# Second expert pass: producing the per-tile first-layer bias on the Pool and Scalar engines through a four-slot ring

A Trainium2 kernel in raw Bass, reviewed for correctness before it was run.

## The reference

~~~python
import numpy as np
import jax
import jax.numpy as jnp
def _softmax(x, axis=-1):
    return jax.nn.softmax(x, axis=axis)
def _gelu(x):
    return jax.nn.gelu(x, approximate=True)
def _silu(x):
    return jax.nn.silu(x)
def _sigmoid(x):
    return jax.nn.sigmoid(x)
def _layernorm(x, axis=-1, eps=1e-05):
    m = jnp.mean(x, axis=axis, keepdims=True)
    v = jnp.var(x, axis=axis, keepdims=True)
    return (x - m) / jnp.sqrt(v + eps)
def _scatter_add(tgt, idx, src, axis=0):
    return tgt.at[idx].add(src)
def _segment_sum(src, seg, n):
    return jax.ops.segment_sum(src, seg, n)
kernel_name = 'mk_macaron_d1_jaxref_r8_90a7e0'
def setup_inputs(seed: int=0):
    np.random.seed(seed)
    _w = jnp.asarray
    def _L0_attn_setup():
        import jax, jax.numpy as jnp
        import numpy as np
        N_HEAD = 16
        EPS = 1e-05
        ROPE_BASE = 10000.0
        key = jax.random.key(seed)
        ks = jax.random.split(key, 6)
        B, T, C = (2, 256, 128)
        s = 0.02
        return {'x': jax.random.normal(ks[0], (B, T, C), dtype=jnp.float32), 'wq': jax.random.normal(ks[1], (C, C), dtype=jnp.float32) * s, 'wk': jax.random.normal(ks[2], (C, C), dtype=jnp.float32) * s, 'wv': jax.random.normal(ks[3], (C, C), dtype=jnp.float32) * s, 'wproj': jax.random.normal(ks[4], (C, C), dtype=jnp.float32) * s, 'g_rms': jnp.ones((C // N_HEAD,), dtype=jnp.float32)}
    _L0_attn_in = _L0_attn_setup()
    def _L0_ffn_setup():
        import jax, jax.numpy as jnp
        import numpy as np
        D_MODEL, D_FF, N_EXP = (128, 512, 8)
        key = jax.random.key(seed)
        ks = jax.random.split(key, 8)
        s = lambda fan_in: 1.0 / np.sqrt(fan_in)
        x = jax.random.normal(ks[0], (4, 256, D_MODEL), dtype=jnp.float32)
        Wr = jax.random.uniform(ks[1], (N_EXP, D_MODEL), jnp.float32, -s(D_MODEL), s(D_MODEL))
        br = jax.random.uniform(ks[2], (N_EXP,), jnp.float32, -s(D_MODEL), s(D_MODEL))
        W1 = jax.random.uniform(ks[3], (N_EXP, D_FF, D_MODEL), jnp.float32, -s(D_MODEL), s(D_MODEL))
        b1 = jax.random.uniform(ks[4], (N_EXP, D_FF), jnp.float32, -s(D_MODEL), s(D_MODEL))
        W2 = jax.random.uniform(ks[5], (N_EXP, D_MODEL, D_FF), jnp.float32, -s(D_FF), s(D_FF))
        b2 = jax.random.uniform(ks[6], (N_EXP, D_MODEL), jnp.float32, -s(D_FF), s(D_FF))
        return {'x': x, 'Wr': Wr, 'br': br, 'W1': W1, 'b1': b1, 'W2': W2, 'b2': b2}
    _L0_ffn_in = _L0_ffn_setup()
    _d = {'L0_attn_x': _L0_attn_in['x'], 'L0_attn_wq': _L0_attn_in['wq'], 'L0_attn_wk': _L0_attn_in['wk'], 'L0_attn_wv': _L0_attn_in['wv'], 'L0_attn_wproj': _L0_attn_in['wproj'], 'L0_attn_g_rms': _L0_attn_in['g_rms'], 'L0_ffn_Wr': _L0_ffn_in['Wr'], 'L0_ffn_br': _L0_ffn_in['br'], 'L0_ffn_W1': _L0_ffn_in['W1'], 'L0_ffn_b1': _L0_ffn_in['b1'], 'L0_ffn_W2': _L0_ffn_in['W2'], 'L0_ffn_b2': _L0_ffn_in['b2']}
    _x0 = _d['L0_attn_x']
    _d['L0_attn_x'] = jax.random.normal(jax.random.fold_in(jax.random.key(seed), 1), (16, 256, 128), dtype=_x0.dtype)
    del _x0
    return _d
def reference(L0_attn_x, L0_attn_wq, L0_attn_wk, L0_attn_wv, L0_attn_wproj, L0_attn_g_rms, L0_ffn_Wr, L0_ffn_br, L0_ffn_W1, L0_ffn_b1, L0_ffn_W2, L0_ffn_b2):
    def _L0_attn_ref(x, wq, wk, wv, wproj, g_rms):
        import jax, jax.numpy as jnp
        import numpy as np
        N_HEAD = 16
        EPS = 1e-05
        ROPE_BASE = 10000.0
        B, T, C = x.shape
        H = N_HEAD
        hd = C // H
        q = (x @ wq.T).reshape(B, T, H, hd)
        k = (x @ wk.T).reshape(B, T, H, hd)
        v = (x @ wv.T).reshape(B, T, H, hd)
        def rms(t):
            var = jnp.mean(t * t, axis=-1, keepdims=True) + EPS
            return g_rms * (t * jax.lax.rsqrt(var))
        q, k = (rms(q), rms(k))
        inv_freq = 1.0 / ROPE_BASE ** (jnp.arange(0, hd, 2, dtype=jnp.float32) / hd)
        freqs = jnp.outer(jnp.arange(T, dtype=jnp.float32), inv_freq)
        cos = jnp.cos(freqs).astype(jnp.bfloat16).astype(jnp.float32)[None, :, None, :]
        sin = jnp.sin(freqs).astype(jnp.bfloat16).astype(jnp.float32)[None, :, None, :]
        def rope(u):
            d = hd // 2
            u1, u2 = (u[..., :d], u[..., d:])
            return jnp.concatenate([u1 * cos + u2 * sin, -u1 * sin + u2 * cos], axis=-1)
        q, k = (rope(q), rope(k))
        qh = q.transpose(0, 2, 1, 3)
        kh = k.transpose(0, 2, 1, 3)
        vh = v.transpose(0, 2, 1, 3)
        scale = 1.0 / jnp.sqrt(jnp.float32(hd))
        scores = jnp.einsum('bhtd,bhsd->bhts', qh, kh) * scale + 1.0
        attn = jax.nn.softmax(scores, axis=-1)
        y = jnp.einsum('bhts,bhsd->bhtd', attn, vh)
        y = y.transpose(0, 2, 1, 3).reshape(B, T, C)
        return y @ wproj.T
    def _L0_ffn_ref(x, Wr, br, W1, b1, W2, b2):
        import jax, jax.numpy as jnp
        import numpy as np
        D_MODEL, D_FF, N_EXP = (128, 512, 8)
        B, S, D = x.shape
        xf = x.reshape(-1, D)
        logits = xf @ Wr.T + br
        expert_idx = jnp.argmax(logits, axis=-1)
        h = jax.nn.relu(jnp.einsum('td,efd->etf', xf, W1) + b1[:, None, :])
        y = jnp.einsum('etf,edf->etd', h, W2) + b2[:, None, :]
        out = y[expert_idx, jnp.arange(xf.shape[0])]
        return out.reshape(B, S, D)
    x = L0_attn_x
    x = x + 0.5 * _L0_ffn_ref(_layernorm(x, axis=-1), L0_ffn_Wr, L0_ffn_br, L0_ffn_W1, L0_ffn_b1, L0_ffn_W2, L0_ffn_b2)
    x = x + _L0_attn_ref(_layernorm(x, axis=-1), L0_attn_wq, L0_attn_wk, L0_attn_wv, L0_attn_wproj, L0_attn_g_rms)
    x = x + 0.5 * _L0_ffn_ref(_layernorm(x, axis=-1), L0_ffn_Wr, L0_ffn_br, L0_ffn_W1, L0_ffn_b1, L0_ffn_W2, L0_ffn_b2)
    return x
_drawn_inputs = setup_inputs
def setup_inputs(seed=0):
    import zlib
    import numpy as np
    out = dict(_drawn_inputs(seed))
    spreads = {'L0_attn_g_rms': (1.0, 0.6)}
    factors = {'L0_attn_wq': 6.196, 'L0_attn_wk': 8.0, 'L0_attn_wv': 5.443, 'L0_attn_wproj': 5.307}
    for name, (base, spread) in spreads.items():
        noise = np.random.default_rng([zlib.crc32(name.encode()), seed]).standard_normal(out[name].shape)
        drawn = base * np.exp(spread * noise) if base else spread * noise
        out[name] = jnp.asarray(drawn.astype(out[name].dtype))
    for name, factor in factors.items():
        out[name] = (out[name] * factor).astype(out[name].dtype)
    return out
~~~

## The kernel before

This version passed the check below.

Parts that the change does not touch are left out, as marked.

~~~python
import concourse.bass as bass
from concourse import mybir
from contextlib import ExitStack
import numpy as np
P = 128
SEQ_TILES = 2
N_SEQ = 16
N_TILES = N_SEQ * SEQ_TILES
T = SEQ_TILES * P
N_HEAD = 16
HD = P // N_HEAD
N_EXP = 8
D_FF = 512
FC = D_FF // P
EPS = 1e-5
S_TILES = N_TILES + N_EXP - 1
N_PAIR = N_TILES // 2
CH = 4
N_CHUNK = N_TILES // CH
GH = 4
N_GRP = N_HEAD // GH
R_XS = 15
FIRST_XS = 7
R_WS = 3
R_YS = 6
LEAD = 5
SPLIT = 3 * HD
R_QK = 8
R_V = 5
MAX_LEAD = 6
QKT_LEAD = 7
FIRST = -20
GROUPS = (8, 16, N_TILES)
SINGLE, SECOND = GROUPS[0] + N_EXP - 1, GROUPS[1] + N_EXP - 1
TAIL_TILE = S_TILES - 6
RAMP_PE = {22: (-19, -18, -17), 23: (-16,), 24: (-15, -14), 25: (-13,), 26: (-12,), 27: (-11, -10), 29: (-9,), 31: (-8, -7)}
RAMP_ACT = dict(RAMP_PE)
RAMP_DVE = {21: (-20,), 24: (-19, -18, -17, -16), 25: (-15, -14, -13), 27: (-12, -11), 28: (-10,), 29: (-9,), 31: (-8,), 32: (-7,)}
RAMP_POOL = {23: (-20, -19, -18, -17, -16), 25: (-15, -14), 27: (-13, -12), 28: (-11, -10), 32: (-9, -8), 33: (-7,), 34: (-6, -5), 36: (-4,),
             37: (-3,), 38: (-2, -1)}
for RAMP_X in (RAMP_PE, RAMP_ACT, RAMP_DVE):
    RAMP_X.update({t: (t - S_TILES,) for t in range(TAIL_TILE, S_TILES)})
RAMP_END = 0
NORM_TILE = {19: 1, 22: 2, 26: 3}
INVERSE_TILE = {20: 1, 23: 2, 27: 3}
HIGH_TILE = {28: 0, 33: 1}
LOW_TILE = 30
GATHERS = {5: 2, 10: 2, 15: 0, 16: 0, 17: 0}
COPY_TILE = {SINGLE + 2: 0, SECOND + 3: 1}
NMAX_TILE = S_TILES - 4
TABLES_TILE = 12
WP_TURN, WP_ROUTER = SINGLE + 1, SINGLE + 2
EARLY_LOADS = {15: (0, 1), 16: (2,), 17: (3,), 18: (4,), 19: (5,), 20: (6,), 21: (7,), 24: (8,), 26: (9,), 28: (10,), 30: (11,),
               32: (12,), 33: (13,), 34: (14,), 35: (15,)}
N_LOT = 1 + N_CHUNK
ROW = P + 3
ROW_STEP = P + 16
CAP = N_TILES * P + P
R_X2 = 15
ROUTE_LOTS = ((0, 12), (12, 20), (20, 26), (26, 32))
LAST_LOT = len(ROUTE_LOTS) - 1
POOL_NORM_AT = {32: 0, 44: 1, 57: 2}
INVERSE_AT = {34: 0, 46: 1, 58: 2}
POOL_LOGITS_AT = {35: 0, 46: 1, 59: 2}
LARGEST_AT = {38: 0, 50: 1, 59: 2}
TIES_AT = {39: 0, 51: 1, 59: 2}
PICK_AT = {42: 0, 51: 1, 59: 2}
SEEN_AT = {46: 0, 54: 1, 60: 2}
RANK_AT = {47: 0, 55: 1, 61: 2}
POOL_SLOT_AT = {47: 0, 55: 1, 61: 2}
DRAIN_AT = 60
STORE_AT = {48: (0,), 49: (1,), 50: (2,), 51: (3, 4), 52: (5, 6), 53: (7, 8), 54: (9, 10), 55: (11,),
            56: (12, 13), 57: (14, 15), 58: (16, 17), 59: (18, 19),
            62: (20, 21), 63: (22, 23, 24), 64: (25,)}
TABLE_AT, SCALE_AT, MORE_AT = 58, 62, 63
FIRST_FULL = ROUTE_LOTS[1][1] - N_EXP + 1
FULL = ROUTE_LOTS[LAST_LOT - 1][1] - N_EXP + 1
TAIL = 65
FIRST_ROWS = 3
PAUSE = 352
LONG_PAUSE = 480
STORES_BEHIND = 4
LATE_LOADS = 3
TABLES = {FIRST_FULL: 3, FULL: 4}
DRAIN = {1: (65,), 2: (66, 67), 3: (68,)}
FILL_MAXIMA = {58: 6}
FILL_FIRST, FILL_START = (22, 5), 3
LAST = {"norm": 0, "inverse": 5, "rank": 9}
DVE_ROPES = 2
XN_AT = {-20: 0, -16: 1, -10: 2, -8: 3, -2: 4}
GATHER_STEP = [0, 1, 2, 3, 4, 5, 6, 9, 10, 13, 14, 17, 18, 21, 22, 25]
def program(nc, x, wqkvT, wpT, g_rms, wrT, br, w1T, b1, w2T, b2,
            ident, before, ones, expert_rank, tile_start, rope_cos, rope_sin, out):
    F32, F32R, I32, BF16 = mybir.dt.float32, mybir.dt.float32r, mybir.dt.int32, mybir.dt.bfloat16
    ALU, ACT, AX = mybir.AluOpType, mybir.ActivationFunctionType, mybir.AxisListType.X
    ds = bass.ds
    rows = nc.dram_tensor("rows", [N_TILES * P, ROW_STEP], F32).ap()
    slots = nc.dram_tensor("slots", [N_EXP * CAP + P, ROW], F32).ap()
    mid = nc.dram_tensor("mid", [S_TILES * P, P], F32).ap()
    mid_first = nc.dram_tensor("mid_first", [SINGLE * P, P], F32).ap()
    mid_second = nc.dram_tensor("mid_second", [SECOND * P, P], F32).ap()
# ... lines 102 to 104 left out
    with ctx:
        def sb(name, shape, dt=F32):
            return ctx.enter_context(nc.sbuf_tensor(name, shape, dt))
        def pb(name, shape=(P, 512), dt=F32):
            return ctx.enter_context(nc.psum_tensor(name, list(shape), dt))
        def sem(name):
            return ctx.enter_context(nc.semaphore(name))
        XX = sb("XX", [P, N_TILES, ROW_STEP])
        X, Rstd, NegMr, Id = XX[:, :, 0:P], XX[:, :, P], XX[:, :, P + 1], XX[:, :, P + 2].bitcast(I32)
        XN = sb("XN", [P, 2 * SEQ_TILES, P])
        Sent = sb("Sent", [P, ROW])
        W2 = sb("W2", [P, N_EXP * D_FF])
        B2 = sb("B2", [P, N_EXP * P])
        B1rows = sb("B1rows", [N_EXP * FC, P])
        B1T = sb("B1T", [P, N_EXP * FC])
        Wqkv = sb("Wqkv", [P, 3 * P + N_EXP])
        WrC = Wqkv[:, 2 * P:2 * P + N_EXP]
# ... lines 122 to 127 left out
        I = sb("I", [P, P])
# ... lines 129 to 180 left out
        Place = sb("Place", [P, N_TILES, N_EXP])
        Mod = sb("Mod", [P, N_TILES], I32)
        Div = sb("Div", [P, N_TILES], I32)
        ModF = sb("ModF", [P, N_TILES], BF16)
        DivF = sb("DivF", [P, N_TILES], BF16)
        Col = sb("Col", [P, P, 2], BF16)
        Tile = sb("Tile", [P, S_TILES, 2], BF16)
        FromEnd = sb("FromEnd", [P, N_TILES], BF16)
        Row = sb("Row", [P, 1])
        AtCol = sb("AtCol", [P, N_PAIR, P, 2], BF16)
        AtTile = sb("AtTile", [P, N_PAIR, S_TILES, 2], BF16)
        ExpC2 = AtTile[:].rearrange("p b t i -> p (b t i)")[:, 0:S_TILES * 3 * N_EXP].rearrange("p (t x) -> p t x", x=3 * N_EXP)
        Ids = sb("Ids", [P, N_PAIR, 2, S_TILES, 2], BF16)
        TokF = sb("TokF", [P, S_TILES])
        TokI = sb("TokI", [P, S_TILES], I32)
        Xs2 = AtCol[:].rearrange("p b d i -> p (b d i)").bitcast(F32)[:, 0:R_X2 * ROW].rearrange("p (u r) -> p u r", r=ROW)
        Xr = sb("Xr", [P, 2, P])
        Pt = sb("Pt", [P, 2, GH, SEQ_TILES, T])
        Xs = Pt[:].rearrange("p u h c t -> p (u h c t)")[:, 0:R_XS * ROW].rearrange("p (u x) -> p u x", x=ROW)
        XT = Pt[:].rearrange("p u h c t -> p (u h c t)").rearrange("p (c x) -> p c x", c=N_CHUNK)
        XsT = sb("XsT", [P, 2, P])
        Ws = sb("Ws", [P, R_WS, D_FF])
        W1 = sb("W1", [P, N_EXP * D_FF])
        Bs = sb("Bs", [P, 2, FC])
        HsT = sb("HsT", [P, 2, FC, P])
        Ys = sb("Ys", [P, R_YS, P])
        QkRaw = sb("QkRaw", [P, 2, SEQ_TILES, 2 * P + N_EXP])
        Vg = sb("Vg", [P, R_V, SEQ_TILES, N_GRP, GH * 32 + HD + 1])
        Sq = sb("Sq", [P, 2, 2, SEQ_TILES, P])
        LgT = Sq[:].rearrange("p u q t d -> p u (q t d)")
        Ss = sb("Ss", [P, 2, SEQ_TILES * 2 * N_HEAD])
        Rr = sb("Rr", [P, 2, SEQ_TILES * 2 * N_HEAD])
        Rot = sb("Rot", [P, 2, 2, SEQ_TILES, P])
        RotB = sb("RotB", [P, 2, SEQ_TILES, P])
        Rn = sb("Rn", [P, 2, SEQ_TILES * 2 * N_HEAD, HD])
        Zero = sb("Zero", [P, HD])
        Unread = sb("Unread", [P, LONG_PAUSE])
        HL = sb("HL", [P, 2, 2, SEQ_TILES, N_HEAD, 4, HD], F32R)
        QkT = sb("QkT", [P, R_QK, 2, T], F32R)
        Smax = sb("Smax", [P, 2, SEQ_TILES, P])
        NmaxT = sb("NmaxT", [P, 2, T], F32R)
        YuT = sb("YuT", [P, N_GRP, T])
        B2row = YuT[0:1].rearrange("p g t -> p (g t)")
        Rden = sb("Rden", [P, SEQ_TILES * N_HEAD // 2, 2])
        Yn = sb("Yn", [P, SEQ_TILES, P])
        Far, After = Yn[:, 0, :].rearrange("p (j e) -> p j e", e=N_EXP), Yn[:, 1, 0:P // 2].bitcast(BF16)
        YnT = sb("YnT", [P, T])
        NotBefore = YnT[:, 0:P]
        PS = pb("PS", [P, 8, 512])
# ... lines 230 to 286 left out
        xsT_ready = sem("xsT_ready")
        bs_ready = sem("bs_ready")
        xb_ready = sem("xb_ready")
        h_ps = sem("h_ps")
        hA_ready = sem("hA_ready")
        hB_ready = sem("hB_ready")
        y_ps = sem("y_ps")
        y_ready = sem("y_ready")
# ... lines 295 to 323 left out
        N_ALL = N_SEQ * N_GRP
        N_CONST = 20
        END = N_ALL + 5
        EVERY = slice(0, N_TILES)
        LOT_ROWS = [slice(a, b) for a, b in ROUTE_LOTS]
# ... lines 329 to 336 left out
        LOT = [None, slice(0, 2), slice(2, CH)] + [slice(CH * c, CH * c + CH) for c in range(1, N_CHUNK)]
        LN = [slice(0, N_TILES)] + LOT[1:] + [slice(a, b) for a, b in ROUTE_LOTS]
        STATS_AT = {(-3, 1)[c - 2] if c < 4 else 8 * c - 26: c + 2 for c in range(2, N_CHUNK)}
        ROOT_AT = {(-2, 2)[c - 2]: c + 2 for c in range(2, 4)}
        ROOT_BETWEEN = {8 * c - 22: c + 2 for c in range(4, N_CHUNK)}
        POOL_LOTS = 6
        GATHER_AT = {}
# ... lines 344 to 348 left out
        TURN_BANKS, LGT_BANKS, LG_BANKS = (0, 1, 4), (2, 3), (6, 5)
        COL_TILES = N_TILES // 4
        HIGH, LOW = ((0, slice(0, 3, 2)), (1, slice(0, 2))), ((0, 1), (1, 2))
# ... lines 352 to 358 left out
        def in_pairs(m):
            return not group(m + MAX_LEAD)
        def max_bank(m, pair):
            return 2 if m < MAX_LEAD else 2 * ((m + pair) % 2)
        FILLED, EMPTIED = {6: filled6, 7: filled7}, {6: emptied6, 7: emptied7}
# ... lines 364 to 390 left out
        def emptied(*key):
            return EMPTIED[where[key][0]], where[key][1]
        def free(*key):
            return EMPTIED[where[key][0]], where[key][1] - 1
        def qkT_bank(m):
            return 7 if m < QKT_LEAD else max_bank(m - 1, 0)
        def qkT_turned(m):
            return filled("qkT", m) if m < QKT_LEAD else (qkT_ps, m - QKT_LEAD + 1)
        def qkT_copied(m):
            return emptied("qkT", m) if m < QKT_LEAD else (qkT_ready, m - QKT_LEAD + 1)
        def norm_seq(n, ahead=0):
            b = [b for b in range(N_SEQ) if n == N_GRP * b - (11 if b < 3 else 10) - ahead]
            return b[0] if b else -1
        def rank_bank(i):
            return bank_of("rank", i)
        def xt_bank(n):
            return n % 2 if n < SINGLE else 0
        def y_bank(n):
            return 6 + n % 2 if n < SINGLE else 1 if n < S_TILES else (1, 6)[n % 2]
        def tile_expert(k, t):
            return (Exp2I if k and t >= FIRST_FULL else ExpI)[0:1, t:t + 1]
        def h_bank(n):
            return 4 if tail(n) else 2 + 2 * ((n - (n >= S_TILES)) % 2)
        def scattered(t):
            return 16 * (len(range(t % R_X2, S_TILES, R_XS)) + t // R_X2 + 1)
        def relus(n):
            return n - min(max(n - TAIL_TILE, 0), S_TILES - TAIL_TILE)
        def tail(n):
            return TAIL_TILE <= n < S_TILES
        def count(first, n, u):
            return len([t for t in range(first, n + 1) if t % R_YS == u])
        @block.sync
        def _(sp):
            for dst, src in ((I, ident), (Wr, wrT)):
                sp.dma_start(dst[:], src).then_inc(turn_in, 16)
            for c in range(N_CHUNK):
                a, b = c * CH, (c + 1) * CH
                sp.dma_start(X[:, a:b, :], x_tiles[:, a:b, :]).then_inc(x_in[c], 16)
            for dst, src in ((Before, before), (Br, br.partition_broadcast(P)),
                             (Rank, expert_rank), (Start, tile_start.rearrange("a t -> (a t)").partition_broadcast(P))):
                sp.dma_start(dst[:], src).then_inc(route_in, 16)
            sp.dma_start(B1rows[:], b1.rearrange("(r p) -> r p", p=P)).then_inc(b1_in, 16)
            sp.dma_start(B2row, b2.unsqueeze(0)).then_inc(b2_in, 16)
            half = N_EXP * D_FF // 2
            sp.dma_start(W1[:, 0:half], w1T[:, 0:half]).then_inc(w1_in, 16)
            sp.wait_ge(const_done, N_CONST)
            sp.wait_ge(ln_shift, 1)
# ... lines 438 to 483 left out
            def fetch_rows(t, first):
                sp.dma_start(Xs2[:, t % R_X2, :], slots[ds(first, P), :]).then_inc(x2_in[t % R_X2], 16)
            def lot_stored(i):
                sp.wait_ge(lot_out[i], 16 * (ROUTE_LOTS[i][1] - ROUTE_LOTS[i][0]))
# ... lines 488 to 497 left out
            for e in range(N_EXP):
                first = sp.value_load(SentI[0:1, e:e + 1], min_val=0, max_val=N_EXP * CAP - P)
                sp.dma_start(slots[ds(first, P), :], Sent[:]).then_inc(sent_out, 16)
            sp.wait_ge(offs_ready, 3)
            firsts = [first_row(FULL + t) for t in range(FIRST_ROWS)]
# ... lines 503 to 512 left out
        def _(pool):
# ... lines 514 to 659 left out
                nc.gpsimd.tensor_tensor(Lg[:, r], Lg[:, r], Br[:].unsqueeze(1).to_broadcast(shape), ALU.add).then_inc(lg_ready, 1)
            lot_steps = [0]
            def lot_link(ins):
                lot_steps[0] += 1
                ins.then_inc(lot_links, 1)
                pool.wait_ge(lot_links, lot_steps[0])
            def over_experts(into, values, r, op):
                lot_link(nc.gpsimd.tensor_tensor(Half[:, r], values[:, r, 0:4], values[:, r, 4:8], op))
                lot_link(nc.gpsimd.tensor_tensor(Half[:, r, 0:2], Half[:, r, 0:2], Half[:, r, 2:4], op))
                lot_link(nc.gpsimd.tensor_tensor(into[:, r], Half[:, r, 0], Half[:, r, 1], op))
            def lot_slots(i):
                r = LOT_ROWS[i]
                shape = [P, r.stop - r.start, N_EXP]
                pool.wait_ge(*emptied("rank", i))
                lot_link(nc.gpsimd.tensor_tensor(Place[:, r], by_tile(SeenE, r), Base[:].unsqueeze(1).to_broadcast(shape), ALU.add))
                lot_link(nc.gpsimd.tensor_tensor(Place[:, r], Place[:, r], by_tile(HotE, r), ALU.mult))
                over_experts(SlotF, Place, r, ALU.add)
                nc.gpsimd.tensor_copy(SlotI[:, r], SlotF[:, r]).then_inc(lot_ready, 1)
            def first_weights():
                pool.wait_ge(slots_ready, 2)
                for t in range(R_WS):
                    e = pool.value_load(tile_expert(1, t), min_val=0, max_val=N_EXP - 1)
                    nc.gpsimd.tensor_copy(Ws[:, (S_TILES + t) % R_WS, :], W1[:, ds(e * D_FF, D_FF)]).then_inc(ws_ready, 1)
            def step(n):
                if STATS_AT.get(n - 1, 0) >= POOL_LOTS:
                    lot_layernorm(STATS_AT[n - 1])
                if seq(n, 16) >= DVE_ROPES:
                    rope(seq(n, 16), 0)
                if norm_seq(n) > 0:
                    split(norm_seq(n))
                if n in POOL_LOGITS_AT:
                    lot_logits(POOL_LOGITS_AT[n])
                if seq(n, 14) >= DVE_ROPES:
                    rope(seq(n, 14), 1)
                for j in GATHER_AT.get(n, ()):
                    fetch(j)
                if n in POOL_NORM_AT:
                    lot_layernorm(N_LOT + 1 + POOL_NORM_AT[n])
                if n in POOL_SLOT_AT:
                    lot_slots(POOL_SLOT_AT[n])
                if n == DRAIN_AT:
                    first_weights()
                    nc.gpsimd.drain()
                for k, j in enumerate(STORE_AT.get(n, ())):
                    pool.wait_ge(exp_ready, min(2 * n + k, 2 * N_ALL))
                    place([i for i, (a, b) in enumerate(ROUTE_LOTS) if a <= j < b][0], j)
            pool.wait_ge(const_done, N_CONST + 1)
# ... lines 707 to 740 left out
        def _(pe):
# ... lines 742 to 789 left out
            def experts(k):
                K0 = k * S_TILES
                def x_transpose(t):
                    n = K0 + t
                    pe.wait_ge(xr_ready, n + 1)
                    if n >= SINGLE:
# ... lines 796 to 799 left out
                def up(t):
                    n = K0 + t
                    pe.wait_ge(xsT_ready, n + 1)
                    pe.wait_ge(ws_ready, n + 1)
                    if n >= 2:
                        done = n if tail(n) else n - 1
                        pe.wait_ge(hA_ready, done)
                        pe.wait_ge(hB_ready, relus(done))
                    for c in range(FC):
                        last = nc.tensor.matmul(PS[:, h_bank(n) + c // 2, (c % 2) * P:(c % 2 + 1) * P],
                                                Ws[:, n % R_WS, c * P:(c + 1) * P], XsT[:, n % 2, :],
                                                start=True, stop=True)
                    last.then_inc(h_ps, 1)
                def down(t, e):
                    n = K0 + t
                    if n == 0:
                        pe.wait_ge(w2_in, 16 * 2)
                    pe.wait_ge(hA_ready, n + 1)
                    pe.wait_ge(hB_ready, relus(n + 1))
                    if SINGLE <= n < S_TILES:
                        pe.wait_ge(y_ready, n)
                    elif n >= 2:
                        pe.wait_ge(y_ready, n - 1)
                    for c in range(FC):
                        last = nc.tensor.matmul(PS[:, y_bank(n), 0:P], HsT[:, n % 2, c, :],
                                                W2[:, ds(e * D_FF + c * P, P)], start=(c == 0), stop=(c == FC - 1))
                    last.then_inc(y_ps, 1)
                def begin():
# ... lines 828 to 832 left out
                def run():
                    for t in range(1 if k else 0, S_TILES + 1):
# ... lines 835 to 840 left out
                        if k and t == LAST["rank"]:
                            rank(LAST_LOT)
                        if not k and tail(t):
                            max_scores(t - TAIL_TILE, 0)
                        if k:
# ... lines 846 to 849 left out
                        if t >= 1:
                            down(t - 1, e)
                        if not k:
                            if t == WP_TURN:
                                wp_turn()
# ... lines 855 to 884 left out
            def max_scores(m, pair):
# ... lines 886 to 889 left out
                if pair == 0 and m == 0:
                    pe.wait_ge(hA_ready, TAIL_TILE)
                    pe.wait_ge(hB_ready, relus(TAIL_TILE))
                if pair == 1 and group(m - MAX_LEAD):
                    pe.wait_ge(exp_ready, 2 * (m - MAX_LEAD) + 1)
# ... lines 895 to 995 left out
            def step(n):
# ... lines 997 to 1004 left out
                if n == TAIL - 1:
                    pe.wait_ge(exp_ready, 2 * n - 1)
                    begin()
                if n < 0 or not group(n + QKT_LEAD):
                    small(n)
                if n == TAIL - 1:
# ... lines 1011 to 1044 left out
            pe.wait_ge(b1_in, 16)
            nc.tensor.transpose(PS[:, 4, 0:N_EXP * FC], B1rows[:], I[0:N_EXP * FC, 0:N_EXP * FC]).then_inc(b1_ps, 1)
            turn_logits(1)
            pe.wait_ge(b2_in, 16)
# ... lines 1049 to 1065 left out
        def _(act):
            def copy(dst, src):
                return nc.scalar.activation(dst, src, ACT.Copy)
            def inverse_deviation(i):
# ... lines 1070 to 1076 left out
            def chunk_copy(c):
                act.wait_ge(xnT_ps, c + 1)
                copy(XT[:, c, :], PS[:, TURN_BANKS[c % len(TURN_BANKS)], :]).then_inc(xnT_ready, 1)
            def logits_copy(r):
                act.wait_ge(lgT_ps, r + 1)
                copy(LgT[:, r, :], PS[:, LGT_BANKS[r], :]).then_inc(lgT_ready, 1)
            def ids():
                act.wait_ge(at_tile, 1)
                act.wait_ge(const_done, N_CONST)
                nc.scalar.activation(Ids[:, :, 1, :, :], AtTile[:], ACT.Copy, scale=Row[:, 0:1]).then_inc(ids_ready, 1)
            def experts(k):
                K0 = k * S_TILES
                def x_evacuate(t):
                    n = K0 + t
                    act.wait_ge(xsT_ps, n + 1)
                    if n >= 2:
                        act.wait_ge(h_ps, n - 1)
                    copy(XsT[:, n % 2, :], PS[:, xt_bank(n), 0:P]).then_inc(xsT_ready, 1)
                def relu(t):
                    n = K0 + t
                    act.wait_ge(h_ps, n + 1)
                    act.wait_ge(bs_ready, n + 1)
                    if n >= 2:
                        act.wait_ge(y_ps, n - 1)
                    for c in range(FC if tail(n) else 2):
                        last = nc.scalar.activation(HsT[:, n % 2, c, :], PS[:, h_bank(n) + c // 2, (c % 2) * P:(c % 2 + 1) * P],
                                                    ACT.Relu, bias=Bs[:, n % 2, c:c + 1])
                    last.then_inc(hA_ready, 1)
                def w_copy(t):
                    n = K0 + t
                    e = act.value_load(tile_expert(k, t), min_val=0, max_val=N_EXP - 1)
                    if n >= R_WS:
                        act.wait_ge(h_ps, n - R_WS + 1)
                    copy(Ws[:, n % R_WS, :], W1[:, ds(e * D_FF, D_FF)]).then_inc(ws_ready, 1)
                def begin():
                    act.wait_ge(slots_ready, 1)
                    act.wait_ge(w1_in, 16 * 2)
                    for t in range(R_WS):
                        w_copy(t)
                def run():
                    x_evacuate(0)
                    for t in range(S_TILES):
                        first = not tail(K0 + t) and not (k and t in DRAIN)
                        if first and t + 1 < S_TILES:
                            x_evacuate(t + 1)
                        relu(t)
                        if k and t == LAST["inverse"]:
                            inverse_deviation(N_LOT + len(ROUTE_LOTS))
                        if not first and t + 1 < S_TILES:
                            x_evacuate(t + 1)
                        if t + R_WS < S_TILES:
                            if k and t == 0:
                                act.wait_ge(ws_ready, K0 + R_WS)
                            if k and t + R_WS in TABLES:
                                act.wait_ge(slots_ready, TABLES[t + R_WS])
                            w_copy(t + R_WS)
                        if k:
                            if t == 0:
                                step(TAIL - 1)
                            for n in DRAIN.get(t, ()):
                                step(n)
                        else:
                            if t == WP_TURN:
                                act.wait_ge(wpT_ps, 1)
                                copy(WpT[:], PS[:, 7, 0:P]).then_inc(wpT_ready, 1)
                            if t in INVERSE_TILE:
                                inverse_deviation(INVERSE_TILE[t])
                            for n in RAMP_ACT.get(t, ()):
                                step(n)
                            if t in HIGH_TILE:
                                high(HIGH_TILE[t])
                return begin, run
            def exps(m, pair):
                act.wait_ge(score_ps, 2 * m + pair + 1)
                if pair == 0 and m == 0:
                    act.wait_ge(y_ready, S_TILES)
                nc.scalar.activation(Pt[:, m % 2, 2 * pair:2 * pair + 2, :, :].rearrange("p h c t -> p (h c t)"),
                                     PS[:, score_bank(m, pair):score_bank(m, pair) + 2, :].rearrange("p h t -> p (h t)"),
                                     ACT.Exp, bias=1.0).then_inc(exp_ready, 1)
            def yu_copy(j):
                b = j // 2
                act.wait_ge(*filled("yu", j))
                if b >= 2:
                    act.wait_ge(*filled("yb", b - 2))
                copy(YuT[:, j % N_GRP, :], PS[:, 6, 0:T]).then_inc(emptied6, 1)
            def max_copy(b):
                act.wait_ge(*filled("nmaxT", b))
                if b >= 2:
                    act.wait_ge(score_ps, 2 * N_GRP * (b - 1))
                nc.scalar.activation(NmaxT[:, b % 2, :], PS[:, bank_of("nmaxT", b), 0:T], ACT.Copy, bias=-1.0, scale=-1.0).then_inc(emptied("nmaxT", b)[0], 1)
            def turn_copy(n):
                b, c = seq(n, -7), seq(n, 17)
                act.wait_ge(*filled("turn", n))
                if b >= 0:
                    last = copy(YnT[:], PS[:, 7, 0:T])
                if c >= 0:
                    if c >= 2:
                        act.wait_ge(*filled("qkv1", c - 2))
                    last = copy(XnT[:, c % 2, 0:T], PS[:, 7, T:2 * T])
                last.then_inc(emptied7, 1)
            def qkv_square(b, tt):
# ... lines 1178 to 1182 left out
            def qkv_copy(b, tt):
                if b >= 2:
                    act.wait_ge(rot_ready, 2 * (b - 2) + 2)
                if b >= R_V:
                    act.wait_ge(*filled("yu", 2 * (b - R_V) + 1))
                copy(QkRaw[:, b % 2, tt, :], PS[:, bank_of(f"qkv{tt}", b), 0:2 * P + N_EXP])
                copy(Vg[:, b % R_V, tt, :, 0:GH * 32].rearrange("p k (h r) -> p k h r", r=32)[:, :, :, 0:HD],
                     PS[:, bank_of(f"qkv{tt}", b), 2 * P + N_EXP:3 * P + N_EXP].rearrange("p (k h d) -> p k h d", k=N_GRP, d=HD)).then_inc(emptied(f"qkv{tt}", b)[0], 1)
            def qkT_copy(m):
                act.wait_ge(*qkT_turned(m))
                if m >= R_QK:
                    act.wait_ge(score_ps, 2 * (m - R_QK + 1))
                copy(QkT[:, m % R_QK].rearrange("p q t -> p (q t)"), PS[:, qkT_bank(m), :]).then_inc(qkT_copied(m)[0], 1)
            def inverse_root(b):
                u = b % 2
                act.wait_ge(ss_ready, b + 1)
                if b >= 2:
                    act.wait_ge(rn_ready, b - 1)
                nc.scalar.activation(Rr[:, u], Ss[:, u], ACT.Ln, scale=1.0 / HD, bias=Eps[:, 0:1]).then_inc(ln_ready, 1)
                act.wait_ge(ln_ready, b + 1)
                nc.scalar.activation(Rr[:, u], Rr[:, u], ACT.Exp, scale=-0.5).then_inc(rr_ready, 1)
# ... lines 1204 to 1218 left out
            def high(b):
                u, n = b % 2, SEQ_TILES * N_HEAD
                act.wait_ge(rn_ready, b + 1)
                for qk, slots in HIGH:
                    hl = HL[:, u, qk].rearrange("p t h s d -> p (t h) s d")
                    last = copy(hl[:, :, slots, :], Rn[:, u, n * qk:n * qk + n].unsqueeze(2).to_broadcast([P, n, 2, HD]))
                last.then_inc(hi_ready, 1)
            def step(n):
                if group(n):
                    exps(n, 0)
                if late(n - 1):
                    second_copy(n - 1)
                if not late(n):
                    small_copy(n)
                if n in ROOT_BETWEEN:
# ... lines 1234 to 1246 left out
                if norm_seq(n, 1) >= 0:
                    inverse_root(norm_seq(n, 1))
                if not late(n):
                    first_copy(n)
                    second_square(n)
# ... lines 1252 to 1262 left out
            act.wait_ge(b1_ps, 1)
            copy(B1T[:], PS[:, 4, 0:N_EXP * FC]).then_inc(b1_ready, 1)
            for i, bank in enumerate(B2_BANKS):
                act.wait_ge(b2_ps, i + 1)
                last = nc.scalar.activation(B2[:, i * D_FF:(i + 1) * D_FF], PS[:, bank, :], ACT.Copy, scale=0.5)
            last.then_inc(b2_ready, 1)
            act.wait_ge(const_done, N_CONST)
            copy(Xs, Zero[:, 0:1].unsqueeze(1).to_broadcast([P, R_XS, ROW])).then_inc(const_done, 1)
            ids()
            begin, run = experts(0)
# ... lines 1273 to 1279 left out
        def _(dve):
# ... lines 1281 to 1327 left out
            def one_hot(r):
                link(nc.vector.tensor_reduce(Mx[:, r], Lg[:, r], AX, ALU.max))
                link(tt_(Hot[:, r], Lg[:, r], over_experts(Mx, r), ALU.is_ge))
                link(tt_(Lg[:, r], Hot[:, r], ranks(r), ALU.mult))
                link(nc.vector.tensor_reduce(Mx[:, r], Lg[:, r], AX, ALU.max))
                link(tt_(Hot[:, r], ranks(r), over_experts(Mx, r), ALU.is_equal))
            def seen(r):
# ... lines 1335 to 1368 left out
            def lot_largest(i):
                r = LOT_ROWS[i]
                dve.wait_ge(lg_ready, i + 1)
                mark(nc.vector.tensor_reduce(Mx[:, r], Lg[:, r], AX, ALU.max))
                settled()
                mark(tt_(by_tile(HotE, r), Lg[:, r], over_experts(Mx, r), ALU.is_ge))
# ... lines 1375 to 1378 left out
            def lot_pick(i):
                r = LOT_ROWS[i]
                settled()
                mark(nc.vector.tensor_reduce(Mx[:, r], Lg[:, r], AX, ALU.max))
                settled()
                mark(tt_(by_tile(HotE, r), ranks(r), over_experts(Mx, r), ALU.is_equal))
# ... lines 1385 to 1502 left out
                dve.wait_ge(ids_ready, 2)
                link(tt_(ExpC2, Ends[:].rearrange("p k e -> p (k e)").unsqueeze(1).to_broadcast(wide),
                         Start[:].unsqueeze(2).to_broadcast(wide), ALU.is_le))
                link(nc.vector.tensor_reduce(ExpF[:], ExpC2, AX, ALU.add))
                link(nc.vector.tensor_copy(ExpI[:], ExpF[:]))
                ts_(ExpI[:], ExpI[:], N_EXP - 1, None, ALU.bitwise_and).then_inc(slots_ready, 1)
                dve.wait_ge(slots_ready, 1)
                dve.wait_ge(b1_ready, 1)
                dve.wait_ge(b2_ready, 1)
            def experts(k):
                K0 = k * S_TILES
                def scale(t):
                    n = K0 + t
                    u, ring, sems, xs = (t % R_X2, R_X2, x2_in, Xs2) if k else (t % R_XS, R_XS, ring_moved, Xs)
                    dve.wait_ge(sems[u], 16 * (t // ring + 1))
                    if n >= 2:
                        dve.wait_ge(xsT_ps, n - 1)
                    nc.vector.scalar_tensor_tensor(out=Xr[:, n % 2, :], in0=xs[:, u, 0:P], scalar=xs[:, u, P:P + 1],
                                                   in1=xs[:, u, P + 1:P + 2].to_broadcast([P, P]),
                                                   op0=ALU.mult, op1=ALU.add).then_inc(xr_ready, 1)
                def load(t):
                    n = K0 + t
                    e = dve.value_load(tile_expert(k, t), min_val=0, max_val=N_EXP - 1)
                    if n >= 2:
                        dve.wait_ge(hA_ready, n - 1)
                        dve.wait_ge(hB_ready, relus(n - 1))
                    tt_(Bs[:, n % 2, :], B1T[:, ds(e * FC, FC)], B1T[:, ds(e * FC, FC)], ALU.max).then_inc(bs_ready, 1)
                    xs = Xs2[:, t % R_X2, 0:P] if k else Xs[:, t % R_XS, 0:P]
                    tt_(xs, xs, B2[:, ds(e * P, P)], ALU.add).then_inc(xb_ready, 1)
                def relu(t):
                    n = K0 + t
                    dve.wait_ge(h_ps, n + 1)
                    dve.wait_ge(bs_ready, n + 1)
                    if n >= 2:
                        dve.wait_ge(y_ps, n - 1)
                    for c in range(2, FC):
                        last = ts_(HsT[:, n % 2, c, :], PS[:, h_bank(n) + 1, (c - 2) * P:(c - 1) * P],
                                   Bs[:, n % 2, c:c + 1], 0.0, ALU.add, ALU.max)
                    last.then_inc(hB_ready, 1)
                def output(t):
                    n = K0 + t
                    dve.wait_ge(y_ps, n + 1)
                    dve.wait_ge(xb_ready, n + 1)
                    if not k and n >= R_YS:
                        dve.wait_ge(y_kept[n % R_YS], 16 * count(0, n - R_YS, n % R_YS))
                    xs = Xs2[:, t % R_X2, 0:P] if k else Xs[:, t % R_XS, 0:P]
                    nc.vector.scalar_tensor_tensor(out=xs if k else Ys[:, n % R_YS, :], in0=PS[:, y_bank(n), 0:P], scalar=0.5, in1=xs,
                                                   op0=ALU.mult, op1=ALU.add).then_inc(y_ready, 1)
                def begin():
                    scale(0)
                    scale(1)
                    load(0)
                def run():
                    for t in range(S_TILES + 1):
                        if not k and tail(t):
                            maxima(t - TAIL_TILE, 0)
                        elif t < S_TILES:
                            relu(t)
                        if k:
                            more_table(t, 0)
                            last_lot(t, 0)
# ... lines 1564 to 1674 left out
            def maxima(m, pair):
# ... lines 1676 to 1680 left out
                nc.vector.tensor_reduce(Smax[:, b % 2, :, at:at + 33:32].rearrange("p t h -> p h t"),
                                        PS[:, max_bank(m, pair):max_bank(m, pair) + 2, :].rearrange("p h (t s) -> p h t s", s=T),
                                        AX, ALU.max).then_inc(smax_ready, 1)
            def y_normalise(b):
                dve.wait_ge(*filled("yb", b))
# ... lines 1686 to 1704 left out
            def small_take(n):
                if seq(n, -5) >= 0:
                    y_normalise(seq(n, -5))
                if seq(n, -8) >= 0:
                    residual(seq(n, -8))
                    if not late(n + 1):
                        residual_stats(seq(n, -8))
            def step(n):
                if n in RANK_AT:
                    lot_take(RANK_AT[n])
                if group(n + MAX_LEAD) and n >= 0:
                    maxima(n + MAX_LEAD, 0)
                if not late(n):
                    small_take(n)
                if late(n) and seq(n - 1, -8) >= 0:
# ... lines 1720 to 1755 left out
            def last_lot(t, place):
# ... lines 1757 to 1762 left out
                if (t, place) == (6, 0):
                    dve.wait_ge(lg_ready, i + 1)
                    mark(nc.vector.tensor_reduce(Mx[:, r], Lg[:, r], AX, ALU.max))
                if (t, place) == (6, 1):
                    settled()
# ... lines 1768 to 1771 left out
                if (t, place) == (7, 0):
                    settled()
                    mark(nc.vector.tensor_reduce(Mx[:, r], Lg[:, r], AX, ALU.max))
                if (t, place) == (7, 1):
                    settled()
# ... lines 1777 to 1850 left out
def kernel(**inputs):
# ... lines 1852 to 1863 left out
    arrays = {
# ... lines 1865 to 1871 left out
        "b1": lay(a["b1"].reshape(N_EXP * D_FF)),
        "w2T": lay(a["W2"].reshape(N_EXP, P, FC, P).transpose(3, 0, 2, 1).reshape(P, N_EXP * D_FF)),
        "b2": lay(a["b2"].reshape(N_EXP * P)),
        "ident": np.eye(P, dtype=np.float32),
        "before": (row[:, None] < row[None, :]).astype(np.float32),
        "ones": np.ones((P, P), np.float32),
        "expert_rank": np.tile(N_EXP - np.arange(N_EXP, dtype=np.float32), (P, 1)),
# ... lines 1879 to 1883 left out
    args = [nc.dram_tensor(n, v.shape, mybir.dt.from_np(v.dtype), kind="ExternalInput").ap() for n, v in arrays.items()]
    out = nc.dram_tensor("out", (N_TILES * P, P), mybir.dt.float32, kind="ExternalOutput").ap()
# ... lines 1886 to 1889 left out
~~~

## The change

The change takes the copy of each tile's first-layer bias out of the Vector engine's `load` in the second expert pass, where that engine is busy. Pool now copies the biases of the first three tiles beside their weights in `first_weights`, and the Scalar engine copies the rest beside the weights in `w_copy`, reusing the expert number it has already loaded. Because biases are now written three tiles ahead, `Bs` grows to `R_BS = 4` slots; `bias(n)` keeps two slots in the first pass and uses four in the second. The Vector engine keeps only the B2 addition in `load`, without the waits that guarded `Bs`.

~~~diff
--- before.py
+++ after.py
@@ -21,8 +21,9 @@
 N_GRP = N_HEAD // GH
 R_XS = 15
 FIRST_XS = 7
 R_WS = 3
+R_BS = 4
 R_YS = 6
 LEAD = 5
 SPLIT = 3 * HD
 R_QK = 8
@@ -200,9 +201,9 @@
         XT = Pt[:].rearrange("p u h c t -> p (u h c t)").rearrange("p (c x) -> p c x", c=N_CHUNK)
         XsT = sb("XsT", [P, 2, P])
         Ws = sb("Ws", [P, R_WS, D_FF])
         W1 = sb("W1", [P, N_EXP * D_FF])
-        Bs = sb("Bs", [P, 2, FC])
+        Bs = sb("Bs", [P, R_BS, FC])
         HsT = sb("HsT", [P, 2, FC, P])
         Ys = sb("Ys", [P, R_YS, P])
         QkRaw = sb("QkRaw", [P, 2, SEQ_TILES, 2 * P + N_EXP])
         Vg = sb("Vg", [P, R_V, SEQ_TILES, N_GRP, GH * 32 + HD + 1])
@@ -410,8 +411,10 @@
         def tile_expert(k, t):
             return (Exp2I if k and t >= FIRST_FULL else ExpI)[0:1, t:t + 1]
         def h_bank(n):
             return 4 if tail(n) else 2 + 2 * ((n - (n >= S_TILES)) % 2)
+        def bias(n):
+            return n % 2 if n < S_TILES else n % R_BS
         def scattered(t):
             return 16 * (len(range(t % R_X2, S_TILES, R_XS)) + t // R_X2 + 1)
         def relus(n):
             return n - min(max(n - TAIL_TILE, 0), S_TILES - TAIL_TILE)
@@ -679,8 +682,9 @@
                 pool.wait_ge(slots_ready, 2)
                 for t in range(R_WS):
                     e = pool.value_load(tile_expert(1, t), min_val=0, max_val=N_EXP - 1)
                     nc.gpsimd.tensor_copy(Ws[:, (S_TILES + t) % R_WS, :], W1[:, ds(e * D_FF, D_FF)]).then_inc(ws_ready, 1)
+                    nc.gpsimd.tensor_copy(Bs[:, bias(S_TILES + t), :], B1T[:, ds(e * FC, FC)]).then_inc(bs_ready, 1)
             def step(n):
                 if STATS_AT.get(n - 1, 0) >= POOL_LOTS:
                     lot_layernorm(STATS_AT[n - 1])
                 if seq(n, 16) >= DVE_ROPES:
@@ -1099,16 +1103,20 @@
                     if n >= 2:
                         act.wait_ge(y_ps, n - 1)
                     for c in range(FC if tail(n) else 2):
                         last = nc.scalar.activation(HsT[:, n % 2, c, :], PS[:, h_bank(n) + c // 2, (c % 2) * P:(c % 2 + 1) * P],
-                                                    ACT.Relu, bias=Bs[:, n % 2, c:c + 1])
+                                                    ACT.Relu, bias=Bs[:, bias(n), c:c + 1])
                     last.then_inc(hA_ready, 1)
                 def w_copy(t):
                     n = K0 + t
                     e = act.value_load(tile_expert(k, t), min_val=0, max_val=N_EXP - 1)
                     if n >= R_WS:
                         act.wait_ge(h_ps, n - R_WS + 1)
                     copy(Ws[:, n % R_WS, :], W1[:, ds(e * D_FF, D_FF)]).then_inc(ws_ready, 1)
+                    if k:
+                        if t >= R_BS:
+                            act.wait_ge(hB_ready, relus(n - R_BS + 1))
+                        copy(Bs[:, bias(n), :], B1T[:, ds(e * FC, FC)]).then_inc(bs_ready, 1)
                 def begin():
                     act.wait_ge(slots_ready, 1)
                     act.wait_ge(w1_in, 16 * 2)
                     for t in range(R_WS):
@@ -1126,8 +1134,9 @@
                             x_evacuate(t + 1)
                         if t + R_WS < S_TILES:
                             if k and t == 0:
                                 act.wait_ge(ws_ready, K0 + R_WS)
+                                act.wait_ge(bs_ready, K0 + R_WS)
                             if k and t + R_WS in TABLES:
                                 act.wait_ge(slots_ready, TABLES[t + R_WS])
                             w_copy(t + R_WS)
                         if k:
@@ -1522,12 +1531,13 @@
                                                    op0=ALU.mult, op1=ALU.add).then_inc(xr_ready, 1)
                 def load(t):
                     n = K0 + t
                     e = dve.value_load(tile_expert(k, t), min_val=0, max_val=N_EXP - 1)
-                    if n >= 2:
-                        dve.wait_ge(hA_ready, n - 1)
-                        dve.wait_ge(hB_ready, relus(n - 1))
-                    tt_(Bs[:, n % 2, :], B1T[:, ds(e * FC, FC)], B1T[:, ds(e * FC, FC)], ALU.max).then_inc(bs_ready, 1)
+                    if not k:
+                        if n >= 2:
+                            dve.wait_ge(hA_ready, n - 1)
+                            dve.wait_ge(hB_ready, relus(n - 1))
+                        tt_(Bs[:, bias(n), :], B1T[:, ds(e * FC, FC)], B1T[:, ds(e * FC, FC)], ALU.max).then_inc(bs_ready, 1)
                     xs = Xs2[:, t % R_X2, 0:P] if k else Xs[:, t % R_XS, 0:P]
                     tt_(xs, xs, B2[:, ds(e * P, P)], ALU.add).then_inc(xb_ready, 1)
                 def relu(t):
                     n = K0 + t
@@ -1536,9 +1546,9 @@
                     if n >= 2:
                         dve.wait_ge(y_ps, n - 1)
                     for c in range(2, FC):
                         last = ts_(HsT[:, n % 2, c, :], PS[:, h_bank(n) + 1, (c - 2) * P:(c - 1) * P],
-                                   Bs[:, n % 2, c:c + 1], 0.0, ALU.add, ALU.max)
+                                   Bs[:, bias(n), c:c + 1], 0.0, ALU.add, ALU.max)
                     last.then_inc(hB_ready, 1)
                 def output(t):
                     n = K0 + t
                     dve.wait_ge(y_ps, n + 1)
~~~

## The check

The check is the build for the chip, then a run in the instruction-level simulator with its race detector on. The run must end, and the outputs must be finite and agree with the reference within bounds. The ways it can end:

A. it passes
B. a data race: two accesses to the same memory (SBUF, PSUM or DRAM) that nothing orders, a PSUM bank conflict among them
C. a semaphore race: a wait that different increments can meet, or an increment or clear that is not ordered with a wait and can change what the wait sees
D. deadlock or hang: instructions wait on each other for ever, whether the build finds the cycle, the simulator stops, or the run times out
E. NaN or inf turns up in an output or on the way
F. wrong values: finite, but they differ from the reference by more than the check allows
G. a read of memory that was never written or still holds another tile's data, or an access out of bounds
H. the build refuses the kernel: no space, an operand or instruction that the hardware rules do not allow, or a check of the builder such as low-precision accumulation
I. the chip stops the program with an error

## The review, before the run

**Slots of `Bs`.** `S_TILES` is 39, so the second pass covers n = 39 to 77. `bias` gives 39→3, 40→0, 41→1, 42→2, 43→3. Pool writes slots 3, 0 and 1. The Scalar engine's first copy (t = 3) writes slot 2, which the first pass never used, so the missing wait for t < `R_BS` is right.

**Pool over first-pass slots 0 and 1.** The last readers are the Scalar engine's relus of tiles 37 and 38. Pool waits `slots_ready >= 2`, a table the Vector engine makes during attention, after its outputs of all 39 tiles. Those outputs wait `y_ps`, and `down` waits `hA_ready`, so the reads are ordered first.

**Reuse in the second pass.** After `relu(t)` the Scalar engine writes tile t+3, whose slot last held tile t-1.
- The Vector engine's read is covered by `act.wait_ge(hB_ready, relus(n - R_BS + 1))`.
- With numbers: n = 43 gives relus(40) = 34. The first pass gives 33 Vector relus (tiles 0 to 32) and tile 39 is the 34th. For n = 77 it is relus(74) = 68, which is tile 73.
- The Scalar engine's own read of tile t-1 is earlier on the same in-order queue. The passing kernel already relies on such an order: `begin` runs `scale(0)`, which reads `xs`, then `load(0)`, which overwrites it with no self-wait.
- Live slots are t to t+3, so four suffice.

**Write before read.** Both relus keep `wait_ge(bs_ready, n + 1)`, so the Scalar engine also waits for its own copy to land.

**Counts of `bs_ready`.** DVE gives 39, Pool 40 to 42, and ACT 43 to 78. ACT waits `bs_ready >= K0 + R_WS` = 42 before its first increment, so increments of the two engines cannot swap. Pool's first follows DVE's 39th through `slots_ready`. No wait can be met by the wrong increment.

**Deadlock.** The new wait for the Vector relu of tile t-1 comes after ACT's `relu(t)`. Before the change, ACT's `relu(t)` itself waited for DVE's `load(t)`, which follows DVE's relu of tile t-1, so the new dependency is no stronger. DVE's relu of tile t already needed ACT's `w_copy(t)` through `ws_ready` and `h_ps`. The bias increment additionally needs only the Vector relu of tile t-4, which DVE has already passed. The drain steps keep their place after `w_copy`.

**Removed waits.** `load` no longer waits `hA_ready`/`hB_ready` when k is 1. What remains there updates `xs`, which only DVE and the row DMAs touch. `HsT` keeps its `y_ps` wait. PE guards the h banks by `hA_ready`/`hB_ready` and the y banks by `y_ready`. No bank gains a reader.

**Lost transitive order from DVE to ACT.** ACT's second-pass relus no longer follow DVE through `bs_ready`. ACT's table reads are still ordered: t = 3 comes after the `ws_ready` wait on Pool, which waited for `slots_ready` 2, and t = 13 and 19 have the explicit `TABLES` waits. The visible `yu_copy` and `turn_copy` have their own `filled` waits. The part not shown is `inverse_deviation` at t = 5. This place deserves the least trust, though an undeclared reliance on a bias semaphore there is unlikely.

**B1T.** ACT writes it at the start. DVE waits `b1_ready` before the first pass, so Pool (through `slots_ready`) and ACT (through first-pass `bs_ready`) are ordered after that write.

**Shapes and rules.** `B1T[:, ds(e * FC, FC)]` is [P, 4] fp32 into a [P, 4] slot, at most column 32 of 32. The register-offset copies have the same form as the `W1` ones. All operands are in SBUF, so Pool is allowed. `Copy` carries the bias unchanged.

**Space.** `Bs` grows by 32 bytes per partition. The visible tensors total about 193 KiB against the roughly 208 KiB that the Trainium skill's SBUF page gives as usable. The hidden allocations cannot be summed, so a small risk remains.

**Numerics.** The old `max(b, b)` was also a copy, so the values are identical.

Chances: A 0.90, B 0.035, C 0.01, D 0.015, E 0.005, F 0.01, G 0.005, H 0.015, I 0.005.
Forecast: A

## The result

The version failed with a data race.

~~~text
RaceCondition: Single-core race (core 0)
WRITE(Bs) without proper synchronization with prior op READ(Bs) which is Activation instruction #658, but this WRITE is only synchronized with Activation instructions through #657.
Prior Instruction I-11774 : ACT Activation wait:S[y_ps]>=44 out=[dt.float32@HsT_set+512:[[1024, 128], [1, 128]]] in=[dt.float32@PS_set+1024:[[4096, 128], [1, 128]], dt.float32@Bs_set+4:[[16, 128], [1, 1]], 1, 0] func=ActivationFunctionType.Relu 
Current Instruction I-11833 : ACT Activation out=[dt.float32@Bs_set+4:[[16, 128], [1, 4]]] in=[dt.float32@B1T_set:R[Activation_tmp_11831][[32, 128], [1, 4]], 0, 1, 0] func=ActivationFunctionType.Copy  update:S[bs_ready]++1
~~~

## The repair

A later version passed the same check. Against the failing version:

~~~diff
--- before.py
+++ after.py
@@ -1108,18 +1108,19 @@
                     last.then_inc(hA_ready, 1)
                 def w_copy(t):
                     n = K0 + t
                     e = act.value_load(tile_expert(k, t), min_val=0, max_val=N_EXP - 1)
                     if n >= R_WS:
                         act.wait_ge(h_ps, n - R_WS + 1)
                     copy(Ws[:, n % R_WS, :], W1[:, ds(e * D_FF, D_FF)]).then_inc(ws_ready, 1)
                     if k:
                         if t >= R_BS:
+                            act.wait_ge(hA_ready, n - R_BS + 1)
                             act.wait_ge(hB_ready, relus(n - R_BS + 1))
                         copy(Bs[:, bias(n), :], B1T[:, ds(e * FC, FC)]).then_inc(bs_ready, 1)
                 def begin():
                     act.wait_ge(slots_ready, 1)
                     act.wait_ge(w1_in, 16 * 2)
                     for t in range(R_WS):
                         w_copy(t)
                 def run():
                     x_evacuate(0)
~~~

## Why

**The two accesses.** The prior instruction waits `S[y_ps]>=44`. In the Scalar engine's `relu` that wait is `act.wait_ge(y_ps, n - 1)`, so n = 45 (t = 6).

The operands agree:
- `HsT_set+512` is half 1, chunk 0.
- `PS_set+1024` is bank 2, and `h_bank(45)` = 2 + 2·((45 − 1) % 2) = 2.
- `Bs_set+4` is slot 1, column 0, and `bias(45)` = 45 % 4 = 1.

So #658 is the c = 0 activation of tile 45's relu.

The current instruction writes four elements at the same `Bs_set+4` from `B1T` and increments `bs_ready`. That is the new `copy(Bs[:, bias(n), :], ...)` in `w_copy`. The next tile to use slot 1 is n = 49 (t = 10), which `run` copies in loop trip t = 7, after `relu(7)`.

**Why nothing orders them.** Slot 1 has two readers for tile 45: Vector's `relu` for chunks 2 and 3, and Scalar's `relu` for chunks 0 and 1. The new guard names only one of them: `act.wait_ge(hB_ready, relus(n - R_BS + 1))` asks for relus(46) = 40, which is Vector's relu of tile 45.

Scalar's own reads are announced by `hA_ready`, which `w_copy` does not wait on. For this pair the checker did not take the order of the Scalar queue as proof that the earlier activation had finished reading.

**Why the message stops at #657.** The order that reaches the write comes through PE.
- For tile 49, `act.wait_ge(h_ps, n - R_WS + 1)` asks for 47, which is `up` of tile 46.
- That `up` waited `hA_ready` for 45, which is Scalar's relu of tile 44, and `xsT_ready` for 47, which is `x_evacuate` of tile 46.
- In trip t = 6 that `x_evacuate(7)` stands directly before `relu(6)`. It therefore fits #657, with the relu's first activation as #658.
- `hA_ready` 46 is first asked for by `down` of tile 45, which PE runs in the trip after that tile's `up`. PE's loop is partly left out, but the message agrees that nothing the write waits on follows that `down`.

**Why trip t = 7 is the one reported.** Each earlier guarded copy has something extra between the read and the write. For trips 2 to 4 it is printed: in trips 1 to 3 (`DRAIN`) `first` is false, so `x_evacuate(t + 1)` stands after `relu(t)`, and the `h_ps` chain above covers the read. Trip 1 has `step(TAIL - 1)` after the read, and trips 5 and 6 have `inverse_deviation` in trip 5. Trip 7 is the first with none of these. For trips 1, 5 and 6 this fits the report, but the bodies of those calls are mostly left out, so it stays an inference. The later trips have the same shape as trip 7, apart from the `slots_ready` waits in trips 10 and 16. No report on them is shown.

**The repair.** It adds one line, `act.wait_ge(hA_ready, n - R_BS + 1)`. For tile 49 it asks for 46. `hA_ready` rises once per tile, on the last activation of Scalar's `relu`, so 46 means tile 45's relu has completed.

This is a real completion wait for the missing reader, so it cures the fault and does not merely silence the report. It cannot block for ever: the increment belongs to `relu(6)`, issued in the same queue one trip earlier. No other line differs, and that version passed the whole check. The four slots, the counts of `bs_ready`, Pool's copies and `load` without its waits therefore needed no change.

**Not settled.** The evidence does not show what the checker allows on Vector. `begin` runs `scale(0)`, `scale(1)`, `load(0)`, where `load(0)` overwrites the rows that `scale(0)` read, with no visible wait on Vector's own completion. That code passes.

## On a chip

Harm on a chip is unlikely, though no chip run is shown. Counted from the code, seven activations stand between tile 45's first relu read and the overwrite of its slot (six after its second read), while the Trainium skill's ScalarE page says back-to-back ACTIVATEs overlap by only about 93 ns and its PSUM page calls the ScalarE queue strict FIFO. That no harm follows is inferred from these.

## The review in hindsight

The review found the right pair of accesses and dismissed it: "The Scalar engine's own read of tile t-1 is earlier on the same in-order queue." It then assumed that queue order is enough, arguing from one Vector pair: "The passing kernel already relies on such an order". That pair is on another engine and another buffer, and nothing printed shows that what the checker accepts on Vector holds on Scalar.

A closer precedent stood among the removed lines. The old `load` ran on Vector and, before writing `Bs`, waited both `hA_ready` and `dve.wait_ge(hB_ready, relus(n - 1))`. Vector's own `relu` increments `hB_ready`, so the passing kernel made the writer of this very buffer wait for its own engine's reads. Moving the writer to Scalar turns `hA_ready` into the own-engine semaphore, and the new code left it out. Comparing the two old waits with the single new one would have shown the gap.

The arithmetic for `hB_ready`, the slot numbers and the order of the `bs_ready` increments was right. `inverse_deviation`, named as least trustworthy, was not the fault.

## What to carry to other kernels

When the writer of a ring buffer moves to another engine, list every reader of a slot and check that a wait, a chain of waits or an explicit drain covers each one before the slot is reused, including a reader on the writer's own engine. In this run the checker reported a Scalar overwrite of bytes that an earlier Scalar instruction read, because no semaphore chain covered that read, although seven activations stood between the two. Compare the old guard with the new one wait by wait: a semaphore that seems redundant because the engine raises it itself may be the ordering that is needed.
